# Linear-attention block of the hybrid kernel: PSUM bank layout of the gate matmuls, and accumulation flags and matmul order in the output and state sums

A Trainium2 kernel in Tile, reviewed for correctness before it was run.

## The reference

~~~python
import numpy as np
import jax
import jax.numpy as jnp
def _softmax(x, axis=-1):
    return jax.nn.softmax(x, axis=axis)
def _gelu(x):
    return jax.nn.gelu(x, approximate=True)
def _silu(x):
    return jax.nn.silu(x)
def _sigmoid(x):
    return jax.nn.sigmoid(x)
def _layernorm(x, axis=-1, eps=1e-05):
    m = jnp.mean(x, axis=axis, keepdims=True)
    v = jnp.var(x, axis=axis, keepdims=True)
    return (x - m) / jnp.sqrt(v + eps)
def _scatter_add(tgt, idx, src, axis=0):
    return tgt.at[idx].add(src)
def _segment_sum(src, seg, n):
    return jax.ops.segment_sum(src, seg, n)
kernel_name = 'mk_hybrid_d1_jaxref_r4_9d0803'
def setup_inputs(seed: int=0):
    np.random.seed(seed)
    _w = jnp.asarray
    def _L0_attn_a_setup():
        import jax, jax.numpy as jnp
        import numpy as np
        HIDDEN = 256
        NUM_HEADS = 16
        NUM_KV = 4
        HEAD_DIM = HIDDEN // NUM_HEADS
        GROUPS = NUM_HEADS // NUM_KV
        SCALE = HEAD_DIM ** 0.5
        key = jax.random.key(seed)
        ks = jax.random.split(key, 9)
        s = 0.02
        B, N = (4, 512)
        return {'x': jax.random.normal(ks[0], (B, N, HIDDEN), dtype=jnp.float32), 'Wq': jax.random.normal(ks[1], (HIDDEN, NUM_HEADS * HEAD_DIM), dtype=jnp.float32) * s, 'bq': jnp.zeros((NUM_HEADS * HEAD_DIM,), dtype=jnp.float32), 'Wk': jax.random.normal(ks[2], (HIDDEN, NUM_KV * HEAD_DIM), dtype=jnp.float32) * s, 'bk': jnp.zeros((NUM_KV * HEAD_DIM,), dtype=jnp.float32), 'Wv': jax.random.normal(ks[3], (HIDDEN, NUM_KV * HEAD_DIM), dtype=jnp.float32) * s, 'bv': jnp.zeros((NUM_KV * HEAD_DIM,), dtype=jnp.float32), 'Wo': jax.random.normal(ks[4], (NUM_HEADS * HEAD_DIM, HIDDEN), dtype=jnp.float32) * s, 'bo': jnp.zeros((HIDDEN,), dtype=jnp.float32)}
    _L0_attn_a_in = _L0_attn_a_setup()
    def _L0_attn_b_setup():
        import jax, jax.numpy as jnp
        import numpy as np
        B, N, EMBED, HEADS = (1, 512, 256, 16)
        HD = EMBED // HEADS
        BASE = 10000.0
        EPS = 1e-05
        def _rope(t):
            d = t.shape[-1]
            n = t.shape[-2]
            inv_freq = 1.0 / BASE ** (jnp.arange(0, d, 2, dtype=jnp.float32) / d)
            pos = jnp.arange(n, dtype=jnp.float32)
            ang = pos[:, None] * inv_freq[None, :]
            cos = jnp.concatenate([jnp.cos(ang), jnp.cos(ang)], axis=-1)
            sin = jnp.concatenate([jnp.sin(ang), jnp.sin(ang)], axis=-1)
            t1, t2 = (t[..., :d // 2], t[..., d // 2:])
            rot = jnp.concatenate([-t2, t1], axis=-1)
            return t * cos + rot * sin
        key = jax.random.key(seed)
        ks = jax.random.split(key, 7)
        s = EMBED ** (-0.5)
        return {'x': jax.random.normal(ks[0], (B, N, EMBED), dtype=jnp.float32), 'Wq': jax.random.normal(ks[1], (EMBED, EMBED), dtype=jnp.float32) * s, 'Wk': jax.random.normal(ks[2], (EMBED, EMBED), dtype=jnp.float32) * s, 'Wv': jax.random.normal(ks[3], (EMBED, EMBED), dtype=jnp.float32) * s, 'Wo': jax.random.normal(ks[4], (EMBED, EMBED), dtype=jnp.float32) * s, 'Wg1': jax.random.normal(ks[5], (EMBED, HD), dtype=jnp.float32) * s, 'Wg2': jax.random.normal(ks[6], (HD, EMBED), dtype=jnp.float32) * HD ** (-0.5), 'ln_w': jnp.ones((EMBED,), dtype=jnp.float32), 'ln_b': jnp.zeros((EMBED,), dtype=jnp.float32)}
    _L0_attn_b_in = _L0_attn_b_setup()
    def _L0_ffn_setup():
        import jax, jax.numpy as jnp
        import numpy as np
        B, S, DIM = (4, 1024, 256)
        BASE_COUPLING = 0.1
        NUM_CYCLES = 3
        def _gelu(x):
            return jax.nn.gelu(x, approximate=False)
        def _coupling_net(h, w1, b1, w2, b2, w3, b3, w4, b4):
            h = _gelu(h @ w1 + b1)
            h = _gelu(h @ w2 + b2)
            h = _gelu(h @ w3 + b3)
            return jax.nn.sigmoid(h @ w4 + b4)
        def _global_net(h, w1, b1, w2, b2, w3, b3):
            h = _gelu(h @ w1 + b1)
            h = _gelu(h @ w2 + b2)
            return jax.nn.sigmoid(h @ w3 + b3)
        def _twist(x):
            o_r, o_i, p_r, p_i = jnp.split(x, 4, axis=-1)
            return jnp.concatenate([p_r, -p_i, -o_r, o_i], axis=-1)
        key = jax.random.key(seed)
        ks = jax.random.split(key, 9)
        d = DIM
        def w(k, fan_in, fan_out):
            return jax.random.normal(k, (fan_in, fan_out), dtype=jnp.float32) / np.sqrt(fan_in).astype(np.float32)
        inp = {'x': jax.random.normal(ks[0], (B, S, d), dtype=jnp.float32)}
        cn_dims = [(d, d), (d, d // 2), (d // 2, d // 4), (d // 4, 1)]
        for i, (a, b) in enumerate(cn_dims):
            inp[f'cn_w{i + 1}'] = w(ks[1 + i], a, b)
            inp[f'cn_b{i + 1}'] = jnp.zeros((b,), dtype=jnp.float32)
        gc_dims = [(d, d // 2), (d // 2, d // 4), (d // 4, 1)]
        for i, (a, b) in enumerate(gc_dims):
            inp[f'gc_w{i + 1}'] = w(ks[5 + i], a, b)
            inp[f'gc_b{i + 1}'] = jnp.zeros((b,), dtype=jnp.float32)
        inp['adaptive_range'] = jnp.full((1,), 0.2, dtype=jnp.float32)
        return inp
    _L0_ffn_in = _L0_ffn_setup()
    _d = {'L0_attn_a_x': _L0_attn_a_in['x'], 'L0_attn_a_Wq': _L0_attn_a_in['Wq'], 'L0_attn_a_bq': _L0_attn_a_in['bq'], 'L0_attn_a_Wk': _L0_attn_a_in['Wk'], 'L0_attn_a_bk': _L0_attn_a_in['bk'], 'L0_attn_a_Wv': _L0_attn_a_in['Wv'], 'L0_attn_a_bv': _L0_attn_a_in['bv'], 'L0_attn_a_Wo': _L0_attn_a_in['Wo'], 'L0_attn_a_bo': _L0_attn_a_in['bo'], 'L0_attn_b_Wq': _L0_attn_b_in['Wq'], 'L0_attn_b_Wk': _L0_attn_b_in['Wk'], 'L0_attn_b_Wv': _L0_attn_b_in['Wv'], 'L0_attn_b_Wo': _L0_attn_b_in['Wo'], 'L0_attn_b_Wg1': _L0_attn_b_in['Wg1'], 'L0_attn_b_Wg2': _L0_attn_b_in['Wg2'], 'L0_attn_b_ln_w': _L0_attn_b_in['ln_w'], 'L0_attn_b_ln_b': _L0_attn_b_in['ln_b'], 'L0_ffn_cn_w1': _L0_ffn_in['cn_w1'], 'L0_ffn_cn_b1': _L0_ffn_in['cn_b1'], 'L0_ffn_cn_w2': _L0_ffn_in['cn_w2'], 'L0_ffn_cn_b2': _L0_ffn_in['cn_b2'], 'L0_ffn_cn_w3': _L0_ffn_in['cn_w3'], 'L0_ffn_cn_b3': _L0_ffn_in['cn_b3'], 'L0_ffn_cn_w4': _L0_ffn_in['cn_w4'], 'L0_ffn_cn_b4': _L0_ffn_in['cn_b4'], 'L0_ffn_gc_w1': _L0_ffn_in['gc_w1'], 'L0_ffn_gc_b1': _L0_ffn_in['gc_b1'], 'L0_ffn_gc_w2': _L0_ffn_in['gc_w2'], 'L0_ffn_gc_b2': _L0_ffn_in['gc_b2'], 'L0_ffn_gc_w3': _L0_ffn_in['gc_w3'], 'L0_ffn_gc_b3': _L0_ffn_in['gc_b3'], 'L0_ffn_adaptive_range': _L0_ffn_in['adaptive_range']}
    _x0 = _d['L0_attn_a_x']
    _d['L0_attn_a_x'] = jax.random.normal(jax.random.fold_in(jax.random.key(seed), 1), (2, 2048, 256), dtype=_x0.dtype)
    del _x0
    return _d
def reference(L0_attn_a_x, L0_attn_a_Wq, L0_attn_a_bq, L0_attn_a_Wk, L0_attn_a_bk, L0_attn_a_Wv, L0_attn_a_bv, L0_attn_a_Wo, L0_attn_a_bo, L0_attn_b_Wq, L0_attn_b_Wk, L0_attn_b_Wv, L0_attn_b_Wo, L0_attn_b_Wg1, L0_attn_b_Wg2, L0_attn_b_ln_w, L0_attn_b_ln_b, L0_ffn_cn_w1, L0_ffn_cn_b1, L0_ffn_cn_w2, L0_ffn_cn_b2, L0_ffn_cn_w3, L0_ffn_cn_b3, L0_ffn_cn_w4, L0_ffn_cn_b4, L0_ffn_gc_w1, L0_ffn_gc_b1, L0_ffn_gc_w2, L0_ffn_gc_b2, L0_ffn_gc_w3, L0_ffn_gc_b3, L0_ffn_adaptive_range):
    def _L0_attn_a_ref(x, Wq, bq, Wk, bk, Wv, bv, Wo, bo):
        import jax, jax.numpy as jnp
        import numpy as np
        HIDDEN = 256
        NUM_HEADS = 16
        NUM_KV = 4
        HEAD_DIM = HIDDEN // NUM_HEADS
        GROUPS = NUM_HEADS // NUM_KV
        SCALE = HEAD_DIM ** 0.5
        B, N, _ = x.shape
        q = x @ Wq + bq
        k = x @ Wk + bk
        v = x @ Wv + bv
        q = q.reshape(B, N, NUM_HEADS, HEAD_DIM).transpose(0, 2, 1, 3)
        q = q.reshape(B, NUM_KV, GROUPS, N, HEAD_DIM).transpose(0, 2, 1, 3, 4)
        k = k.reshape(B, N, NUM_KV, HEAD_DIM).transpose(0, 2, 1, 3)
        v = v.reshape(B, N, NUM_KV, HEAD_DIM).transpose(0, 2, 1, 3)
        scores = jnp.einsum('bghnd,bhsd->bghns', q, k)
        attn = jax.nn.softmax(scores / SCALE, axis=-1)
        out = jnp.einsum('bghns,bhsd->bghnd', attn, v)
        out = out.transpose(0, 3, 1, 2, 4).reshape(B, N, NUM_HEADS * HEAD_DIM)
        return out @ Wo + bo
    def _L0_attn_b_ref(x, Wq, Wk, Wv, Wo, Wg1, Wg2, ln_w, ln_b):
        import jax, jax.numpy as jnp
        import numpy as np
        B, N, EMBED, HEADS = (1, 512, 256, 16)
        HD = EMBED // HEADS
        BASE = 10000.0
        EPS = 1e-05
        def _rope(t):
            d = t.shape[-1]
            n = t.shape[-2]
            inv_freq = 1.0 / BASE ** (jnp.arange(0, d, 2, dtype=jnp.float32) / d)
            pos = jnp.arange(n, dtype=jnp.float32)
            ang = pos[:, None] * inv_freq[None, :]
            cos = jnp.concatenate([jnp.cos(ang), jnp.cos(ang)], axis=-1)
            sin = jnp.concatenate([jnp.sin(ang), jnp.sin(ang)], axis=-1)
            t1, t2 = (t[..., :d // 2], t[..., d // 2:])
            rot = jnp.concatenate([-t2, t1], axis=-1)
            return t * cos + rot * sin
        b, n, _ = x.shape
        q = jax.nn.silu(x @ Wq)
        k = jax.nn.silu(x @ Wk)
        v = x @ Wv
        split = lambda t: t.reshape(b, n, HEADS, HD).transpose(0, 2, 1, 3)
        q, k, v = (split(q), split(k), split(v))
        q = _rope(q)
        k = _rope(k)
        energy = jnp.einsum('bhnd,bhmd->bhnm', q, k)
        mask = jnp.tril(jnp.ones((n, n), dtype=energy.dtype))
        energy = energy * mask
        out = jnp.einsum('bhnm,bhmd->bhnd', energy, v)
        out = out.transpose(0, 2, 1, 3).reshape(b, n, EMBED)
        gate = jax.nn.sigmoid(x @ Wg1 @ Wg2)
        out = out * gate
        mu = out.mean(axis=-1, keepdims=True)
        var = ((out - mu) ** 2).mean(axis=-1, keepdims=True)
        out = (out - mu) / jnp.sqrt(var + EPS) * ln_w + ln_b
        return out @ Wo
    def _L0_ffn_ref(x, cn_w1, cn_b1, cn_w2, cn_b2, cn_w3, cn_b3, cn_w4, cn_b4, gc_w1, gc_b1, gc_w2, gc_b2, gc_w3, gc_b3, adaptive_range):
        import jax, jax.numpy as jnp
        import numpy as np
        B, S, DIM = (4, 1024, 256)
        BASE_COUPLING = 0.1
        NUM_CYCLES = 3
        def _gelu(x):
            return jax.nn.gelu(x, approximate=False)
        def _coupling_net(h, w1, b1, w2, b2, w3, b3, w4, b4):
            h = _gelu(h @ w1 + b1)
            h = _gelu(h @ w2 + b2)
            h = _gelu(h @ w3 + b3)
            return jax.nn.sigmoid(h @ w4 + b4)
        def _global_net(h, w1, b1, w2, b2, w3, b3):
            h = _gelu(h @ w1 + b1)
            h = _gelu(h @ w2 + b2)
            return jax.nn.sigmoid(h @ w3 + b3)
        def _twist(x):
            o_r, o_i, p_r, p_i = jnp.split(x, 4, axis=-1)
            return jnp.concatenate([p_r, -p_i, -o_r, o_i], axis=-1)
        global_context = x.mean(axis=1, keepdims=True)
        gf = _global_net(global_context, gc_w1, gc_b1, gc_w2, gc_b2, gc_w3, gc_b3)
        out = x
        for _ in range(NUM_CYCLES):
            tf = _coupling_net(out, cn_w1, cn_b1, cn_w2, cn_b2, cn_w3, cn_b3, cn_w4, cn_b4)
            combined = 0.7 * gf + 0.3 * tf
            coupling = BASE_COUPLING + adaptive_range * (combined - 0.5) * 2.0
            out = out + coupling * _twist(out)
        return out
    x = L0_attn_a_x
    x = x + _L0_attn_a_ref(_layernorm(x, axis=-1), L0_attn_a_Wq, L0_attn_a_bq, L0_attn_a_Wk, L0_attn_a_bk, L0_attn_a_Wv, L0_attn_a_bv, L0_attn_a_Wo, L0_attn_a_bo)
    x = x + _L0_ffn_ref(_layernorm(x, axis=-1), L0_ffn_cn_w1, L0_ffn_cn_b1, L0_ffn_cn_w2, L0_ffn_cn_b2, L0_ffn_cn_w3, L0_ffn_cn_b3, L0_ffn_cn_w4, L0_ffn_cn_b4, L0_ffn_gc_w1, L0_ffn_gc_b1, L0_ffn_gc_w2, L0_ffn_gc_b2, L0_ffn_gc_w3, L0_ffn_gc_b3, L0_ffn_adaptive_range)
    x = x + _L0_attn_b_ref(_layernorm(x, axis=-1), L0_attn_b_Wq, L0_attn_b_Wk, L0_attn_b_Wv, L0_attn_b_Wo, L0_attn_b_Wg1, L0_attn_b_Wg2, L0_attn_b_ln_w, L0_attn_b_ln_b)
    x = x + _L0_ffn_ref(_layernorm(x, axis=-1), L0_ffn_cn_w1, L0_ffn_cn_b1, L0_ffn_cn_w2, L0_ffn_cn_b2, L0_ffn_cn_w3, L0_ffn_cn_b3, L0_ffn_cn_w4, L0_ffn_cn_b4, L0_ffn_gc_w1, L0_ffn_gc_b1, L0_ffn_gc_w2, L0_ffn_gc_b2, L0_ffn_gc_w3, L0_ffn_gc_b3, L0_ffn_adaptive_range)
    return x
_drawn_inputs = setup_inputs
def setup_inputs(seed=0):
    import zlib
    import numpy as np
    out = dict(_drawn_inputs(seed))
    spreads = {'L0_attn_a_bq': (0.0, 0.8),
     'L0_attn_a_bk': (0.0, 0.8),
     'L0_attn_a_bv': (0.0, 0.1),
     'L0_attn_a_bo': (0.0, 0.1),
     'L0_attn_b_ln_w': (1.0, 0.2),
     'L0_attn_b_ln_b': (0.0, 0.1),
     'L0_ffn_cn_b1': (0.0, 0.8),
     'L0_ffn_cn_b2': (0.0, 0.8),
     'L0_ffn_cn_b3': (0.0, 0.8),
     'L0_ffn_gc_b1': (0.0, 0.8),
     'L0_ffn_gc_b2': (0.0, 0.8)}
    factors = {'L0_attn_a_Wq': 8.0,
     'L0_attn_a_Wk': 8.0,
     'L0_attn_a_Wv': 8.0,
     'L0_ffn_cn_w1': 4.834,
     'L0_ffn_cn_w2': 5.05,
     'L0_ffn_cn_w3': 3.992,
     'L0_ffn_cn_w4': 4.475,
     'L0_ffn_gc_w1': 8.0,
     'L0_ffn_gc_w2': 8.0,
     'L0_ffn_gc_w3': 3.377}
    for name, (base, spread) in spreads.items():
        noise = np.random.default_rng([zlib.crc32(name.encode()), seed]).standard_normal(out[name].shape)
        drawn = base * np.exp(spread * noise) if base else spread * noise
        out[name] = jnp.asarray(drawn.astype(out[name].dtype))
    for name, factor in factors.items():
        out[name] = (out[name] * factor).astype(out[name].dtype)
    return out
~~~

## The kernel before

This version failed with a data race:

~~~text
PsumBankConflict: PSUM bank conflict (core 0): PE WRITE(pgate0_1_22329) and the earlier PE WRITE(pgate0_1_22329) both use PSUM bank 5, partitions 0-31, and nothing orders them: the earlier instruction is PE instruction #8919 and engine PE is only synchronized with PE instructions through #8913. PSUM collision: two Tensor Engine matmuls from different row tiles (stationary operands at SBUF partitions 64 and 0, tiling mode 64x128) write the same PSUM bank quadrant (partitions 0-127 and 0-127) without ordering. The PE array runs different row tiles of one tiling mode concurrently; on trn2 this is NRT error 1004 (PSUM_COLLISION) at 4 or more fp32 columns per matmul and silently wrong sums at 1-2 columns. Order the two with a semaphore wait, or put them on different banks. (neuron-cc's scheduler fences such pairs, in a pass concourse does not run; Tile serializes the accesses to each PSUM bank.)
Prior Instruction I-22331 :  PE Matmult wait:S[DMAHW1_49]>=2256 out=[dt.float32@pgate0_1_22329_set+256:[[512, 128], [1, 256]]] in=[dt.float32@g10_22318_set+16384:[[256, 64], [1, 256]], dt.float32@b_wg2_21116_set+16512:[[256, 64], [1, 128]]] start_tensor_calc=True stop_tensor_calc=True tile_size=(64, 128) tile_position=(64, 0) 
[cut]
~~~

Parts that the change does not touch are left out, as marked.

~~~python
from contextlib import ExitStack
import numpy as np
import concourse.bass as bass
import concourse.tile as tile
from concourse import mybir
from concourse._compat import with_exitstack
F32 = mybir.dt.float32
F32R = mybir.dt.float32r
AF = mybir.ActivationFunctionType
ALU = mybir.AluOpType
AX = mybir.AxisListType
PSUM = bass.MemoryType.PSUM
P = 128
B, N, D = 2, 2048, 256
T = B * N
BLK = 512
NB = T // BLK
BPB = N // BLK
KB = N // P
HD = 16
KV = 4
G = 4
EPS = 1e-5
# ... lines 24 to 29 left out
_CONST, _NCONST = _columns(
# ... lines 31 to 35 left out
_WA, _NWA = _columns(
# ... lines 37 to 41 left out
_WF, _NWF = _columns(
    [
        ("w1", 2 * D), ("w2", 2 * P), ("w3", 64), ("w4", P), ("b1", 2), ("b2", 1), ("b3", 1), ("b4", 1),
        ("g1", 2 * P), ("g2", 64), ("g3", P), ("gb1", 1), ("gb2", 1), ("gb3", 1), ("range", 1),
    ]
)
_WB, _NWB = _columns(
    [
        ("wq", 2 * D), ("wk", 2 * D), ("wv", 2 * D), ("wo", 2 * D), ("wg1", 2 * HD), ("wg2", D),
        ("lnw", 2), ("lnb", 2),
    ]
# ... lines 53 to 64 left out
def tile_hybrid(ctx: ExitStack, tc: tile.TileContext, x: bass.AP, consts: bass.AP, wa_d: bass.AP, wf_d: bass.AP, wb_d: bass.AP, out: bass.AP):
    nc = tc.nc
    mm = nc.tensor.matmul
    keep = ctx.enter_context(tc.tile_pool(name="keep", bufs=1))
    small = keep.tile([P, _CONST["cos"][0]], F32, name="small")
    weights = {}
    xs = keep.tile([P, T // P, D], F32, name="xs")
    zq = keep.tile([P, 2, T], F32, name="zq")
# ... lines 73 to 82 left out
    def statistics(of, sb, name, eps=EPS):
        st = sb.tile([P, 4, 6], F32, tag="ln_st", name=f"st_{name}")
        mv = sb.tile([P, 4, 2], F32, tag="ln_mv", name=f"mv_{name}")
# ... lines 86 to 88 left out
        rs = sb.tile([P, 4], F32, tag="ln_rs", name=f"rs_{name}")
# ... lines 90 to 92 left out
    def normalize(z, of, sb, name, on_act=False):
        mv, rs = statistics(of, sb, name)
        if on_act:
            nb = sb.tile([P, 4], F32, tag="ln_nb", name=f"nb_{name}")
            nc.vector.scalar_tensor_tensor(nb, mv[:, :, 0], -1.0, rs, ALU.mult, ALU.mult)
        for t in range(4):
            if on_act:
                nc.scalar.activation(z[:, t, :], of(t), AF.Identity, bias=nb[:, t : t + 1], scale=rs[:, t : t + 1])
            else:
                nc.vector.tensor_scalar(z[:, t, :], of(t), mv[:, t, 0:1], rs[:, t : t + 1], ALU.subtract, ALU.mult)
    def turn(z, bank, evacuate):
        for c in range(2):
            tr = bank(c)
            for t in range(4):
                nc.tensor.transpose(tr[:, t * P : (t + 1) * P], z[:, t, c * P : (c + 1) * P], ident)
            evacuate(c, tr)
    def attention_a():
        with ExitStack() as st:
            hold = st.enter_context(tc.tile_pool(name="a_hold", bufs=1))
            qT = zq
            kP = [hold.tile([P, T], F32R, name=f"a_kP{p}") for p in range(2)]
            vA = hold.tile([P, T // P, P], F32, name="a_v")
            mrows = [[hold.tile([P, BLK], F32R, name=f"a_m{i}_{p}") for p in range(2)] for i in range(2)]
            pick = hold.tile([P, P], F32R, name="a_pick")
            wvb = hold.tile([P, _WA["wq"][0] - _WA["wv"][0]], F32, name="wvb")
            wk = hold.tile([P, 2, 64], F32, name="a_wk")
            wq = hold.tile([P, 2, D], F32, name="a_wq")
            wo = hold.tile([P, 2, D], F32, name="a_wo")
            bk = hold.tile([64, 1], F32, name="a_bk")
            bq = hold.tile([P, 2], F32, name="a_bq")
            bo = hold.tile([P, 2], F32, name="a_bo")
            bo_row = hold.tile([P, D], F32, name="a_bo_row")
            wv, bv = wvb[:, 0 : 2 * P].rearrange("p (c m) -> p c m", c=2), wvb[:, 2 * P :]
            sb = st.enter_context(tc.tile_pool(name="a_sb", bufs=2))
            dram = st.enter_context(tc.tile_pool(name="a_dram", bufs=2, space=bass.MemoryType.DRAM))
            pss = st.enter_context(tc.tile_pool(name="a_s", bufs=3, space=PSUM))
            psp = st.enter_context(tc.tile_pool(name="a_p", bufs=4, space=PSUM))
            pav = st.enter_context(tc.tile_pool(name="a_av", bufs=1, space=PSUM))
            def setup():
                wkb = sb.tile([P, 2 * P], F32, tag="pb", name="wkb", bufs=1)
                wqb = sb.tile([P, 2 * G * P], F32, tag="oc", name="wqb", bufs=1)
# ... lines 134 to 141 left out
            def rows():
                dbq = wa_d[:, slice(*_WA["bq"])].rearrange("p (m e) -> p m e", e=2)
                dwo = wa_d[:, slice(*_WA["wo"])].rearrange("p (m e d) -> p m e d", e=2, d=D)
                heads = [(32 * r, e, 64 * e + 16 * r) for r in range(KV) for e in range(2)]
                for r in range(KV):
                    nc.gpsimd.dma_start(bk[16 * r : 16 * r + 16, :], wa_d[32 * r : 32 * r + 16, slice(*_WA["bk"])])
                for of, e, to in heads:
                    nc.gpsimd.dma_start(bq[to : to + 16, :], dbq[of : of + 16, :, e])
                yield
                for of, e, to in heads:
                    nc.sync.dma_start(wo[to : to + 16, :, :], dwo[of : of + 16, :, e, :])
                nc.sync.dma_start(bo, wa_d[:, slice(*_WA["bo"])])
                db = sb.tile([P, 2, P], F32, tag="pb", name="a_db", bufs=1)
                for c in range(2):
                    nc.vector.tensor_scalar(db[:, c, :], ident, bo[:, c : c + 1], None, ALU.mult)
                pb = psp.tile([P, BLK], F32, tag="p", name="a_pb")
                mm(pb[:, 0:D], ones, db.rearrange("p c f -> p (c f)"), start=True, stop=True)
                nc.vector.tensor_copy(bo_row, pb[:, 0:D])
                yield
            def spread(to, of, queues):
                n = 0
                for r in range(KV):
                    for c, half in enumerate(of):
                        at = 64 * (r % 2) + 16 * c
                        queues[n % len(queues)].dma_start(
                            to[r // 2][at : at + 16, :].bitcast(F32), half[16 * r : 16 * r + 16, :]
                        )
                        n += 1
# ... lines 170 to 172 left out
            def load(j, ld, more):
                next(more, None)
                z = ld.tile([P, 4, D], F32, tag="z", name=f"z{j}")
                normalize(z, lambda t: xs[:, 4 * j + t, :], ld, f"a{j}")
                yield
                zb = ld.tile([P, 2, BLK], F32, tag="zb", name=f"zb{j}")
                turn(
                    z, lambda c: psp.tile([P, BLK], F32, tag="p", name=f"tr{j}_{c}"),
# ... lines 181 to 183 left out
                pk = psp.tile([P, BLK], F32, tag="p", name=f"pk{j}")
                for c in range(2):
                    mm(pk[0:64, :], wk[:, c, :], zb[:, c, :], start=(c == 0), stop=(c == 1))
                kf = ld.tile([64, BLK], F32, tag="kf", name=f"kf{j}", bufs=1)
                nc.scalar.activation(kf, pk[0:64, :], AF.Identity, bias=bk)
                kh = ld.tile([64, BLK], F32R, tag="kh", name=f"kh{j}", bufs=1)
# ... lines 190 to 196 left out
                for m in range(2):
                    pq = psp.tile([P, BLK], F32, tag="p", name=f"pq{j}_{m}")
                    for c in range(2):
                        mm(pq, wq[:, c, m * P : (m + 1) * P], zb[:, c, :], start=(c == 0), stop=(c == 1))
                    nc.scalar.activation(
                        qT[:, m, j * BLK : (j + 1) * BLK], pq, AF.Identity, bias=bq[:, m : m + 1]
                    )
                    yield
                pv = psp.tile([P, 4, P], F32, tag="p", name=f"pv{j}")
                for t in range(4):
                    for c in range(2):
                        mm(pv[:, t, :], zb[:, c, t * P : (t + 1) * P], wv[:, c, :], start=(c == 0), stop=(c == 1))
                nc.vector.tensor_tensor(
                    vA[:, 4 * j : 4 * j + 4, :], pv, bv.unsqueeze(1).to_broadcast([P, 4, P]), ALU.add
# ... lines 211 to 214 left out
            def project(u):
                j, g = units[u]
                if g % 2 == 0:
                    qf = qT[:, g // 2, j * BLK : (j + 1) * BLK]
                    qh = sb.tile([P, BLK], F32R, tag="qh", name=f"qh{u}", bufs=2)
                    nc.vector.tensor_copy(qh, qf)
                    ql = sb.tile([P, BLK], F32, tag="ql", name=f"ql{u}", bufs=2)
                    nc.gpsimd.tensor_tensor(ql, qf, qh.bitcast(F32), ALU.subtract)
                    halves[j] = qh.bitcast(F32), ql
                qP = [sb.tile([P, BLK], F32R, tag=f"qP{p}", name=f"qP{u}_{p}", bufs=3) for p in range(2)]
                rows_g = slice(64 * (g % 2), 64 * (g % 2) + 64)
                spread(qP, [t[rows_g, :] for t in halves[j] * 2], [nc.sync, nc.gpsimd] if u == 0 else [nc.sync])
                queries[u] = qP
            later = []
            def largest():
                for u, (j, g) in enumerate(units):
                    k0 = (j // BPB) * N
                    qP = queries[u]
                    mx = sb.tile([P, 4, KV, 4], F32, tag="mx", name=f"mx{u}")
                    def step(kb, qi, r):
                        s = pss.tile([P, BLK], F32, tag="s", name=f"s{u}_{kb}_{qi}_{r}")
                        row = slice(64 * (r % 2), 64 * (r % 2) + 64)
                        mm(
                            s, qP[r // 2][row, qi * P : (qi + 1) * P],
                            kP[r // 2][row, k0 + kb * BLK : k0 + (kb + 1) * BLK], start=True, stop=True,
                        )
                        nc.vector.tensor_reduce(mx[:, qi, r : r + 1, kb], s, AX.X, ALU.max)
# ... lines 242 to 246 left out
                    nm = sb.tile([P, 4, KV], F32, tag="nm", name=f"nm{u}")
                    nc.vector.tensor_reduce(nm, mx, AX.X, ALU.max, negate=True)
                    mt = sb.tile([P, 4, KV, 2], F32, tag="mt", name=f"mt{u}")
                    nc.vector.tensor_copy(mt[:, :, :, 0].bitcast(F32R), nm)
                    nc.vector.tensor_tensor(mt[:, :, :, 1], nm, mt[:, :, :, 0], ALU.subtract)
                    def turn_maxima(u=u, mt=mt):
                        pm = psp.tile([P, BLK], F32, tag="p", name=f"pm{u}")
# ... lines 254 to 257 left out
                        mr = sb.tile([2 * KV, BLK], F32, tag="mr", name=f"mr{u}", bufs=1)
# ... lines 259 to 267 left out
            def finish(u, av):
                j, g = units[u]
                m, e = g // 2, 64 * (g % 2)
                avs = sb.tile([P, BLK], F32, tag="avs", name=f"avs{u}")
                nc.scalar.copy(avs, av)
                if g == 0:
# ... lines 274 to 276 left out
                    outs[j] = [sb.tile([P, 2, BLK], F32, tag=t, name=f"{t}{j}", bufs=1) for t in ("oc", "sums")]
                oc, sums = outs[j]
                ds, dr = (dram.tile([KV, BLK], F32, tag=t, name=f"{t}{u}") for t in ("ds", "dr"))
                nc.sync.dma_start(ds, avs[16:P:32, :])
                rs = sb.tile([P, 16], F32, tag="rs", name=f"rs{u}")
# ... lines 282 to 297 left out
                if g == G - 1:
                    for t in range(4):
                        po = psp.tile([P, BLK], F32, tag="p", name=f"po{j}_{t}")
                        for h in range(2):
                            mm(po[:, 0:D], oc[:, h, t * P : (t + 1) * P], wo[:, h, :], start=(h == 0), stop=(h == 1))
                        nc.vector.tensor_tensor(xs[:, 4 * j + t, :], xs[:, 4 * j + t, :], po[:, 0:D], ALU.add)
                        yield
# ... lines 305 to 309 left out
            def spaced(gens, every):
                live, waiting, n = [], list(gens), 0
                while live or waiting:
                    if waiting and n % every == 0:
                        live.append(waiting.pop(0))
                    live = [g for g in live if next(g, "end") != "end"]
# ... lines 316 to 318 left out
            LEAD, ROUNDS = 64 + 16, 6
            loads = ExitStack()
            ld = loads.enter_context(tc.tile_pool(name="a_ld", bufs=2, side="right"))
# ... lines 322 to 330 left out
            for n, _ in enumerate(spaced((load(j, ld, iter(())) for j in range(BPB)), 3)):
                if n == ROUNDS - 1:
                    project(0)
                for _ in range(4):
                    if n >= ROUNDS and steps < 16 * ((n - ROUNDS + 1) // 3 + 1):
                        next(ahead)
                        steps += 1
# ... lines 338 to 348 left out
            def weigh(u, kb, es):
                for r in range(KV):
                    mm(
                        av[32 * r : 32 * r + 32, :], vA[:, units[u][0] // BPB * KB + kb, 32 * r : 32 * r + 32], es[r],
                        start=(kb == 0), stop=(kb == KB - 1),
                    )
            for u, kb in ((u, kb) for u in range(len(units)) for kb in range(KB)):
# ... lines 356 to 358 left out
                def score(r):
                    row = slice(64 * (r % 2), 64 * (r % 2) + 64)
                    t.append(psp.tile([P, BLK], F32, tag="p", name=f"p{u}_{kb}_{r}"))
                    mm(t[r], kP[r // 2][row, k0 : k0 + P], qP[r // 2][row, :], start=True, stop=False)
                def shift(r):
                    row = slice(64 * (r % 2), 64 * (r % 2) + 64)
                    mm(t[r], pick[row, :], mrow[r // 2][row, :], start=False, stop=True)
                def exp(r):
                    es.append(sb.tile([P, BLK], F32, tag="e", name=f"e{u}_{kb}_{r}", bufs=8))
                    nc.scalar.activation(es[r], t[r], AF.Exp, scale=1.0 / HD**0.5)
                ready = list(later)
                later.clear()
# ... lines 371 to 390 left out
                if last is not None:
                    if last[1] == 0:
                        av = pav.tile([P, BLK], F32, tag="av", name=f"av{last[0]}")
# ... lines 394 to 397 left out
                if kb > 1:
                    next(done, None)
                if kb == 4 and u + 2 < len(units):
                    project(u + 2)
                if kb % 2 == 0 and rest is not None and next(rest, "end") == "end":
                    rest = None
                    loads.close()
                    late = ctx.enter_context(tc.tile_pool(name="late", bufs=1, side="right"))
                    for n, (name, of) in enumerate((("wf", wf_d), ("wb", wb_d))):
                        weights[name] = late.tile([P, of.shape[1]], F32, name=name)
                        nc.sync.dma_start(weights[name], of)
                    for name in ("w4", "b3"):
                        at = slice(*_WF[name])
                        nc.sync.dma_start(weights["wf"][64:P, at], wf_d[0:64, at])
            weigh(*last)
            for _ in finish(last[0], av):
                pass
    def ffn_norm(n, j, sb, bank, part):
        z = sb.tile([P, 4, D], F32, tag="zt", name=f"zt{n}_{j}", bufs=2)
        normalize(z, lambda t: xs[:, 4 * j + t, :], sb, f"f{n}_{j}", on_act=True)
        yield
        turn(
            z, lambda c: bank(f"ztr{n}_{j}_{c}"),
            lambda c, tr: nc.scalar.activation(
                zq[:, c, j * BLK : (j + 1) * BLK], tr, AF.Copy, accum_out=part[:, c, j : j + 1]
# ... lines 423 to 425 left out
    def ffn(n, part, store, extra):
# ... lines 427 to 431 left out
        b1, b2 = view(wf, _WF, "b1"), view(wf, _WF, "b2")
        g1 = view(wf, _WF, "g1").rearrange("p (c m) -> p c m", c=2)
        g2, g3 = view(wf, _WF, "g2"), view(wf, _WF, "g3", 64)
        with ExitStack() as st:
            hold = st.enter_context(tc.tile_pool(name=f"f{n}_hold", bufs=1, reuse_waits="tile"))
            sb = st.enter_context(tc.tile_pool(name=f"f{n}_sb", bufs=3, reuse_waits="tile"))
            ps = st.enter_context(tc.tile_pool(name=f"f{n}_ps", bufs=8, space=PSUM, reuse_waits="tile"))
            def bank(name):
                return ps.tile([P, BLK], F32, tag="ps", name=name)
            hb4 = hold.tile([P, 1], F32, name=f"f{n}_hb4")
            nc.vector.tensor_scalar(hb4, view(wf, _WF, "b4"), 0.5, None, ALU.mult)
            hgb3 = hold.tile([P, 1], F32, name=f"f{n}_hgb3")
            nc.vector.tensor_scalar(hgb3, view(wf, _WF, "gb3"), 0.5, None, ALU.mult)
            beta = hold.tile([P, 1], F32, name=f"f{n}_beta")
            nc.vector.tensor_scalar(beta, view(wf, _WF, "range"), 0.3, sign, ALU.mult, ALU.mult)
            alphas = {}
            def norm(j):
                return ffn_norm(n, j, sb, bank, part)
            def context(b):
                t = f"f{n}_{b}"
                gm = hold.tile([P, 2], F32, name=f"gm{t}")
                nc.vector.tensor_reduce(gm, part[:, :, b * BPB : (b + 1) * BPB], AX.X, ALU.add)
                nc.vector.tensor_scalar(gm, gm, 1.0 / N, None, ALU.mult)
                p1 = bank(f"p1{t}")
                for c in range(2):
                    mm(p1[:, 0:1], g1[:, c, :], gm[:, c : c + 1], start=(c == 0), stop=(c == 1))
                h1 = hold.tile([P, 1], F32, name=f"gh1{t}")
                nc.scalar.activation(h1, p1[:, 0:1], AF.Gelu, bias=view(wf, _WF, "gb1"))
                yield
                p2 = bank(f"p2{t}")
                mm(p2[0:64, 0:1], g2, h1, start=True, stop=True)
                h2 = hold.tile([64, 1], F32, name=f"gh2{t}")
                nc.scalar.activation(h2, p2[0:64, 0:1], AF.Gelu, bias=view(wf, _WF, "gb2", 64))
                yield
                p3 = bank(f"p3{t}")
                mm(p3[:, 0:1], g3, h2, start=True, stop=True)
                tg = hold.tile([P, 1], F32, name=f"tg{t}")
                nc.scalar.activation(tg, p3[:, 0:1], AF.Tanh, bias=hgb3, scale=0.5)
                alphas[b] = hold.tile([P, 1], F32, name=f"alpha{t}")
                nc.vector.tensor_scalar(alphas[b], tg, 0.7, view(wf, _WF, "range"), ALU.mult, ALU.mult)
                nc.vector.tensor_scalar(alphas[b], alphas[b], 0.1, sign, ALU.add, ALU.mult)
                yield
            def cycle(i, pair):
# ... lines 475 to 477 left out
                a1 = [sb.tile([P, 2, BLK], F32, tag="a1", name=f"a1{t}_{e}", bufs=4) for e in range(2)]
                for e in range(2):
                    for m in range(2):
                        q1 = bank(f"q1{t}_{e}_{m}")
                        for c in range(2):
                            mm(q1, w1[:, c, m * P : (m + 1) * P], zs[e][:, c, :], start=(c == 0), stop=(c == 1))
                        nc.scalar.activation(a1[e][:, m, :], q1, AF.Gelu, bias=b1[:, m : m + 1])
                yield
                a2 = [sb.tile([P, BLK], F32, tag="a2", name=f"a2{t}_{e}", bufs=4) for e in range(2)]
                for e in range(2):
                    q2 = bank(f"q2{t}_{e}")
                    for c in range(2):
                        mm(q2, w2[:, c, :], a1[e][:, c, :], start=(c == 0), stop=(c == 1))
                    nc.scalar.activation(a2[e], q2, AF.Gelu, bias=b2)
                yield
                q3 = bank(f"q3{t}")
                for e in range(2):
                    mm(q3[64 * e : 64 * e + 64, :], w3, a2[e], start=True, stop=True)
                a3 = sb.tile([P, BLK], F32, tag="a3", name=f"a3{t}", bufs=2)
                nc.scalar.activation(a3, q3, AF.Gelu, bias=b3)
                yield
                q4 = [bank(f"q4{t}_{e}") for e in range(2)]
                for e in range(2):
                    row = slice(64 * e, 64 * e + 64)
                    mm(q4[e], w4[row, :], a3[row, :], start=True, stop=True)
                for e in range(2):
                    tt = sb.tile([P, BLK], F32, tag="tt", name=f"tt{t}_{e}")
                    nc.scalar.activation(tt, q4[e], AF.Tanh, bias=hb4, scale=0.5)
                    cs = sb.tile([P, BLK], F32, tag="cs", name=f"cs{t}_{e}")
                    nc.vector.tensor_scalar(cs, tt, beta, alphas[js[e] // BPB], ALU.mult, ALU.add)
                    z = zs[e]
                    t0 = sb.tile([P, BLK], F32, tag="t0", name=f"t0{t}_{e}")
                    t1 = sb.tile([P, BLK], F32, tag="t1", name=f"t1{t}_{e}")
# ... lines 511 to 517 left out
                for e in range(2):
                    j = js[e]
                    for h in range(2):
                        tr = bank(f"tr{t}_{e}_{h}")
                        for q in range(2):
                            at = slice((2 * h + q) * P, (2 * h + q + 1) * P)
                            for c in range(2):
                                nc.tensor.transpose(tr[:, q * D + c * P : q * D + (c + 1) * P], zs[e][:, c, at], ident)
                        half = tokens(j)[:, 2 * h : 2 * h + 2, :]
                        nc.vector.tensor_tensor(half, half, tr.rearrange("p (q d) -> p q d", q=2), ALU.add)
                    if store:
                        s0 = (j % BPB) * BLK
# ... lines 530 to 536 left out
            else:
                work = [context(0), cycle(0, 0), context(1)] + [cycle(0, pair) for pair in range(1, NB // 2)]
            work += [extra(bank)]
            _staggered(work + [cycle(i, pair) for i in (1, 2) for pair in range(NB // 2)])
    class LinearAttention:
        pass
    def linear_setup(la, hold):
        wb = weights["wb"]
        la.part = hold.tile([P, 2, NB], F32, name="b_part")
        la.rope = hold.tile([P, 2, N], F32, name="rope")
        nc.sync.dma_start(la.rope.rearrange("p a n -> p (a n)"), consts[:, _CONST["cos"][0] :])
        la.wg1 = hold.tile([P, 2, 32], F32, name="b_wg1")
        la.wg2 = hold.tile([P, D], F32, name="b_wg2")
        la.wo = hold.tile([P, 2, D], F32, name="b_wo")
        la.shift = hold.tile([P, D], F32, name="b_shift")
        la.veo = [hold.tile([P, 2 * (D + HD)], F32, name=f"b_veo{i}") for i in range(3)]
        for t in [la.wg1, la.wg2] + la.veo:
            nc.gpsimd.memset(t, 0.0)
        for g in range(4):
            nc.sync.dma_start(la.wg2[32 * g : 32 * g + HD, :], wb_d[0:HD, slice(*_WB["wg2"])])
        nc.gpsimd.tensor_copy(la.wg1[:, :, 0:HD], view(wb, _WB, "wg1").rearrange("p (c m) -> p c m", c=2))
    def linear_weights(la, hold, bank):
# ... lines 559 to 561 left out
        sg = hold.tile([P, 1], F32, name="b_sg")
        nc.vector.tensor_reduce(sg, const("rot"), AX.X, ALU.add, negate=True)
        nc.vector.tensor_scalar(la.rope[:, 1, :], la.rope[:, 1, :], sg, None, ALU.mult)
        lb = hold.tile([P, 2, P], F32, name="b_lb")
# ... lines 566 to 568 left out
        yield
        pw = bank("b_pw")
        for c in range(2):
            mm(pw[:, 0:D], mean_w, la.wo[:, c, :], start=(c == 0), stop=(c == 1))
        for c in range(2):
            mm(pw[:, D : 2 * D], lb[:, c, :], wo[:, c, :], start=(c == 0), stop=(c == 1))
        nc.vector.tensor_copy(la.shift, pw[:, D : 2 * D])
        nc.vector.tensor_tensor(la.wo, la.wo, pw[:, 0:D].unsqueeze(1).to_broadcast([P, 2, D]), ALU.subtract)
        yield
    def attention_b(la):
# ... lines 579 to 583 left out
        with ExitStack() as st:
            sb = st.enter_context(tc.tile_pool(name="b_sb", bufs=2, reuse_waits="tile"))
            ps = st.enter_context(tc.tile_pool(name="b_ps", bufs=7, space=PSUM, reuse_waits="tile"))
            ps_state = st.enter_context(tc.tile_pool(name="b_state", bufs=1, space=PSUM, reuse_waits="tile"))
            sums = ps_state.tile([P, B, 2, P], F32, name="b_sums")
            states = [None] * B
            def bank(name):
                return ps.tile([P, BLK], F32, tag="ps", name=name)
            def project(w, z, name, evacuate):
                for m in range(2):
                    p = bank(f"p{name}_{m}")
                    for c in range(2):
                        mm(p, w[:, c, m * P : (m + 1) * P], z[:, c, :], start=(c == 0), stop=(c == 1))
                    evacuate(m, p)
            def by_tokens(z, w, h, name):
                p = bank(f"p{name}_{h}")
                for q in range(2):
                    t = 2 * h + q
                    for c in range(2):
                        mm(
                            p[:, q * D : (q + 1) * D], z[:, c, t * P : (t + 1) * P], w[:, c, :],
                            start=(c == 0), stop=(c == 1),
                        )
                return p
            def rotate(a, n0, name):
                c, s = (la.rope[:, i, n0 : n0 + BLK].unsqueeze(1).to_broadcast([P, 2, BLK]) for i in range(2))
                r = sb.tile([P, 2, BLK], F32, tag=f"rot{name[0]}", name=f"rot{name}")
                nc.gpsimd.tensor_tensor(r, a, c, ALU.mult)
                t = sb.tile([P, 2, BLK], F32, tag="swap", name=f"swap{name}")
# ... lines 613 to 616 left out
            def block(j):
                b, i = j // BPB, j % BPB
                n0 = i * BLK
                zt = sb.tile([P, 4, D], F32, tag="zt", name=f"bzt{j}")
                normalize(zt, lambda t: xs[:, 4 * j + t, :], sb, f"b{j}", on_act=True)
                nc.gpsimd.tensor_tensor(
                    tokens(j), tokens(j), la.shift.unsqueeze(1).to_broadcast([P, 4, D]), ALU.add
                )
                yield
                z = sb.tile([P, 2, BLK], F32, tag="z", name=f"bz{j}", bufs=1)
                turn(zt, lambda c: bank(f"bztr{j}_{c}"), lambda c, tr: nc.scalar.copy(z[:, c, :], tr))
                yield
                qs = sb.tile([P, 2, BLK], F32, tag="qs", name=f"qs{j}", bufs=1)
                project(wq, z, f"q{j}", lambda m, p: nc.scalar.activation(qs[:, m, :], p, AF.Silu))
                q = rotate(qs, n0, f"q{j}")
                yield
                ks = sb.tile([P, 2, BLK], F32, tag="ks", name=f"ks{j}", bufs=1)
                project(wk, z, f"k{j}", lambda m, p: nc.scalar.activation(ks[:, m, :], p, AF.Silu))
                k = rotate(ks, n0, f"k{j}")
                yield
                pg = bank(f"pg{j}")
                for h in range(2):
                    for c in range(2):
                        at = 32 * (2 * h + c)
                        mm(
                            pg[at : at + 32, 0 : BLK // 2], la.wg1[:, c, :], z[:, c, h * BLK // 2 : (h + 1) * BLK // 2],
                            start=True, stop=True,
                        )
                g1 = sb.tile([P, BLK // 2], F32, tag="g1", name=f"g1{j}", bufs=1)
                nc.scalar.copy(g1, pg[:, 0 : BLK // 2])
                v = sb.tile([P, 4, D], F32, tag="v", name=f"bv{j}")
                def values(h):
                    p = by_tokens(z, wv, h, f"v{j}")
                    nc.scalar.copy(v[:, 2 * h : 2 * h + 2, :].rearrange("p t d -> p (t d)"), p)
                values(0)
                gate = sb.tile([P, 2, BLK], F32, tag="gate", name=f"gate{j}")
                pgate = [bank(f"pgate{j}_{m}") for m in range(2)]
                for m, h in ((0, 0), (1, 1), (1, 0), (0, 1)):
                    row = slice(64 * h, 64 * h + 64)
                    mm(
                        pgate[m][:, h * BLK // 2 : (h + 1) * BLK // 2], la.wg2[row, m * P : (m + 1) * P], g1[row, :],
                        start=True, stop=True,
                    )
                for m in range(2):
                    nc.scalar.activation(gate[:, m, :], pgate[m], AF.Tanh, scale=0.5)
                yield
                values(1)
                kt = sb.tile([P, 4, D], F32, tag="kt", name=f"kt{j}", bufs=1)
                for h in range(2):
                    pt = bank(f"pt{j}_{h}")
                    for t in range(2):
                        at = slice((2 * h + t) * P, (2 * h + t + 1) * P)
                        for c in range(2):
                            nc.tensor.transpose(pt[:, t * D + c * P : t * D + (c + 1) * P], k[:, c, at], ident)
                    nc.scalar.copy(kt[:, 2 * h : 2 * h + 2, :].rearrange("p t d -> p (t d)"), pt)
                yield
                og = sb.tile([P, 2, BLK], F32, tag="og", name=f"og{j}", bufs=1)
                qeo, ens = {}, {}
                def ready(t):
                    tok = slice(t * P, (t + 1) * P)
                    qeo[t] = sb.tile([P, 2, 2, P], F32, tag="qeo", name=f"qeo{j}_{t}", bufs=3)
                    for e, name in enumerate(("even", "odd")):
                        nc.scalar.activation(qeo[t][:, :, e, :], q[:, :, tok], AF.Copy, scale=const(name))
                    to = la.veo[(4 * j + t) % 3].rearrange("p (e y) -> p e y", e=2)[:, :, 0:D]
                    nc.scalar.copy(
                        to.rearrange("p e (h x) -> p e h x", x=32)[:, :, :, 0:HD],
                        v[:, t, :].rearrange("p (h e x) -> p e h x", e=2, x=HD),
                    )
                def energies(t):
                    tok = slice(t * P, (t + 1) * P)
                    if t < 3:
                        ready(t + 1)
                    pes = [bank(f"pe{j}_{t}_{w}") for w in range(4)]
                    for c in range(2):
                        for w in range(4):
                            row = slice(32 * w, 32 * w + 32)
                            mm(
                                pes[w][:, 2 * c * P : (2 * c + 2) * P], k[row, c, tok], qeo[t][row, c, :, :],
                                start=True, stop=True,
                            )
                    ens[t] = [sb.tile([P, 4, P], F32, tag="en", name=f"en{j}_{t}_{w}", bufs=8) for w in range(4)]
                    for w in range(4):
                        nc.vector.tensor_tensor(
                            ens[t][w], pes[w].rearrange("p (h n) -> p h n", h=4),
                            const("triu").unsqueeze(1).to_broadcast([P, 4, P]), ALU.mult,
                        )
                def output(t):
                    tok = slice(t * P, (t + 1) * P)
                    en, state = ens.pop(t), states[b]
                    po = bank(f"bpo{j}_{t}")
                    if state is not None:
                        for c in range(2):
                            mm(
                                po[:, c * P : (c + 1) * P], state[:, c, :], q[:, c, tok],
                                start=True, stop=False, skip_group_check=True,
                            )
                    for c in range(2):
                        for w in range(4):
                            d0 = c * P + 32 * w
                            for e in range(2):
                                mm(
                                    po[32 * w : 32 * w + 32, c * P : (c + 1) * P],
                                    la.veo[(4 * j + t) % 3][:, e * D + d0 : e * D + d0 + 32], en[w][:, 2 * c + e, :],
                                    start=(state is None and e == 0), stop=(e == 1), skip_group_check=True,
                                )
                    nc.vector.scalar_tensor_tensor(
                        og[:, :, tok], gate[:, :, tok], 1.0, po[:, 0 : 2 * P].rearrange("p (c m) -> p c m", c=2),
                        ALU.add, ALU.mult,
                    )
                def learn(t):
                    if i == BPB - 1 and t == 3:
                        return
                    for c in range(2):
                        cs = slice(c * P, (c + 1) * P)
                        mm(
                            sums[:, b, c, :], kt[:, t, cs], v[:, t, cs],
                            start=(i == 0 and t == 0), stop=True, skip_group_check=True,
                        )
                    states[b] = sb.tile([P, 2, P], F32, tag="state", name=f"state{j}_{t}", bufs=3)
                    nc.vector.tensor_tensor(
                        states[b], sums[:, b, :, :], const("diag").unsqueeze(1).to_broadcast([P, 2, P]), ALU.mult
                    )
                ready(0)
                yield
                for t in range(4):
                    energies(t)
                    yield
                    output(t)
                    learn(t)
                pw = [by_tokens(og, la.wo, 0, f"w{j}")]
                pog = []
                for h in range(2):
                    pog.append(bank(f"pog{j}_{h}"))
                    for t in range(2):
                        at = slice((2 * h + t) * P, (2 * h + t + 1) * P)
                        for c in range(2):
                            nc.tensor.transpose(pog[h][:, t * D + c * P : t * D + (c + 1) * P], og[:, c, at], ident)
                _, rs = statistics(
# ... lines 755 to 762 left out
                yield
                yield from ffn_norm(1, j, sb, bank, la.part)
            work, live, n = [block(j) for j in range(NB)], [], 0
            while live or work:
                if work and n % 5 == 0:
                    live.append(work.pop(0))
                live = [g for g in live if next(g, "end") != "end"]
                n += 1
    attention_a()
    with ExitStack() as st:
        hold = st.enter_context(tc.tile_pool(name="b_hold", bufs=1, reuse_waits="tile"))
        la = LinearAttention()
        part = hold.tile([P, 2, NB], F32, name="f_part")
        linear_setup(la, hold)
        ffn(0, part, False, lambda bank: linear_weights(la, hold, bank))
        attention_b(la)
        ffn(1, la.part, True, lambda bank: iter(()))
def _constants():
    f = np.arange(P)
# ... lines 782 to 821 left out
def kernel(**inputs):
# ... lines 823 to 844 left out
    wf = {
        "w1": _rows(f["cn_w1"]), "w2": _rows(f["cn_w2"]), "w3": f["cn_w3"],
        "w4": np.broadcast_to(f["cn_w4"], (64, P)),
        "b1": _column(f["cn_b1"]), "b2": f["cn_b2"][:, None], "b3": f["cn_b3"][:, None], "b4": everywhere(f["cn_b4"]),
        "g1": _rows(f["gc_w1"]), "g2": f["gc_w2"], "g3": np.broadcast_to(f["gc_w3"], (64, P)),
        "gb1": f["gc_b1"][:, None], "gb2": f["gc_b2"][:, None], "gb3": everywhere(f["gc_b3"]),
        "range": everywhere(f["adaptive_range"]),
    }
    wb = {
        "wq": _rows(b["Wq"]), "wk": _rows(b["Wk"]), "wv": _rows(b["Wv"]), "wo": _rows(b["Wo"]),
        "wg1": _rows(b["Wg1"]), "wg2": b["Wg2"], "lnw": _column(b["ln_w"]), "lnb": _column(b["ln_b"]),
    }
    arrays = {
# ... lines 858 to 862 left out
    }
    nc = bacc.Bacc("TRN2", target_bir_lowering=False, num_devices=1)
    args = [
        nc.dram_tensor(name, v.shape, mybir.dt.from_np(v.dtype), kind="ExternalInput").ap() for name, v in arrays.items()
    ]
    args.append(nc.dram_tensor("out", (B, N, D), F32, kind="ExternalOutput").ap())
# ... lines 869 to 873 left out
~~~

## The change

The gate projection now gives each token half its own PSUM bank, so both matmuls into a bank come from the same 64-row tile of the PE array, and two activations scatter the halves back into `gate`. The output accumulation clears a bank's written bits once, at its first matmul (once per partition quadrant when there is no carried state), and lets later column groups overwrite or add by those bits. The running key-value sums of both batches share one bank, and only the very first matmul into it clears the bits. The even/odd loop now lies outside the loop over column tiles, so neighbouring matmuls land in different column tiles.

~~~diff
--- before.py
+++ after.py
@@ -649,17 +649,16 @@
                     p = by_tokens(z, wv, h, f"v{j}")
                     nc.scalar.copy(v[:, 2 * h : 2 * h + 2, :].rearrange("p t d -> p (t d)"), p)
                 values(0)
                 gate = sb.tile([P, 2, BLK], F32, tag="gate", name=f"gate{j}")
-                pgate = [bank(f"pgate{j}_{m}") for m in range(2)]
-                for m, h in ((0, 0), (1, 1), (1, 0), (0, 1)):
-                    row = slice(64 * h, 64 * h + 64)
-                    mm(
-                        pgate[m][:, h * BLK // 2 : (h + 1) * BLK // 2], la.wg2[row, m * P : (m + 1) * P], g1[row, :],
-                        start=True, stop=True,
-                    )
+                pgate = [bank(f"pgate{j}_{h}").rearrange("p (m n) -> p m n", m=2) for h in range(2)]
                 for m in range(2):
-                    nc.scalar.activation(gate[:, m, :], pgate[m], AF.Tanh, scale=0.5)
+                    for h in range(2):
+                        row = slice(64 * h, 64 * h + 64)
+                        mm(pgate[h][:, m, :], la.wg2[row, m * P : (m + 1) * P], g1[row, :], start=True, stop=True)
+                for h in range(2):
+                    half = gate[:, :, h * BLK // 2 : (h + 1) * BLK // 2]
+                    nc.scalar.activation(half, pgate[h], AF.Tanh, scale=0.5)
                 yield
                 values(1)
                 kt = sb.tile([P, 4, D], F32, tag="kt", name=f"kt{j}", bufs=1)
                 for h in range(2):
@@ -707,18 +706,18 @@
                     if state is not None:
                         for c in range(2):
                             mm(
                                 po[:, c * P : (c + 1) * P], state[:, c, :], q[:, c, tok],
-                                start=True, stop=False, skip_group_check=True,
+                                start=(c == 0), stop=False, skip_group_check=True,
                             )
                     for c in range(2):
-                        for w in range(4):
-                            d0 = c * P + 32 * w
-                            for e in range(2):
+                        for e in range(2):
+                            for w in range(4):
+                                d0 = c * P + 32 * w
                                 mm(
                                     po[32 * w : 32 * w + 32, c * P : (c + 1) * P],
                                     la.veo[(4 * j + t) % 3][:, e * D + d0 : e * D + d0 + 32], en[w][:, 2 * c + e, :],
-                                    start=(state is None and e == 0), stop=(e == 1), skip_group_check=True,
+                                    start=(state is None and c == e == 0), stop=(e == 1), skip_group_check=True,
                                 )
                     nc.vector.scalar_tensor_tensor(
                         og[:, :, tok], gate[:, :, tok], 1.0, po[:, 0 : 2 * P].rearrange("p (c m) -> p c m", c=2),
                         ALU.add, ALU.mult,
@@ -729,9 +728,9 @@
                     for c in range(2):
                         cs = slice(c * P, (c + 1) * P)
                         mm(
                             sums[:, b, c, :], kt[:, t, cs], v[:, t, cs],
-                            start=(i == 0 and t == 0), stop=True, skip_group_check=True,
+                            start=(j == t == c == 0), stop=True, skip_group_check=True,
                         )
                     states[b] = sb.tile([P, 2, P], F32, tag="state", name=f"state{j}_{t}", bufs=3)
                     nc.vector.tensor_tensor(
                         states[b], sums[:, b, :, :], const("diag").unsqueeze(1).to_broadcast([P, 2, P]), ALU.mult
~~~

## The check

The check is the build for the chip, then a run in the instruction-level simulator with its race detector on. The run must end, and the outputs must be finite and agree with the reference within bounds. The ways it can end:

A. it passes
B. a data race: two accesses to the same memory (SBUF, PSUM or DRAM) that nothing orders, a PSUM bank conflict among them
C. a semaphore race: a wait that different increments can meet, or an increment or clear that is not ordered with a wait and can change what the wait sees
D. deadlock or hang: instructions wait on each other for ever, whether the build finds the cycle, the simulator stops, or the run times out
E. NaN or inf turns up in an output or on the way
F. wrong values: finite, but they differ from the reference by more than the check allows
G. a read of memory that was never written or still holds another tile's data, or an access out of bounds
H. the build refuses the kernel: no space, an operand or instruction that the hardware rules do not allow, or a check of the builder such as low-precision accumulation
I. the chip stops the program with an error

## The review, before the run

**Gate banks (the place of the earlier conflict).** `pgate[h]` is one bank, viewed as `[P, 2, 256]`. The order is (m0,h0), (m0,h1), (m1,h0), (m1,h1). Bank 0 is written only from `row = slice(0, 64)` and bank 1 only from rows 64–127, so no bank sees two row tiles. The second `start=True` in a bank clears written bits but not data, and the first group is already complete.

Shapes agree: stationary `[64,128]`, moving `[64,256]`, output `[128,256]`. `half = gate[:, :, 256h:256h+256]` and `pgate[h]` are both `[P, 2, 256]`, with m as the feature half and h as the token half. That is the layout that `gate[:, :, tok]` reads later. Two slots of `ps` are live, as before, and first written in the same order.

**Other row tiles after that point, not yet reached by the failed run.** `energies` uses rows 32w into `pes[w]`. Both values of c go to the same bank from the same row tile, and the four w have four banks. `output`, `learn`, `by_tokens` and the transposes contract over all 128 partitions. When a slot is reused, the new writer waits for the ACT or DVE reader, which itself waited for the old PE writes.

**Output accumulation with a carried state.** The c=0 matmul has `start=(c == 0)` and M=128, so it clears the bits of all four quadrants of the bank. The c=1 matmul has no start, finds clear bits on columns 128–255, and overwrites. The sixteen `veo` matmuls then add. The old flags cleared c=0's bits when c=1 started, which would have dropped the state term of c=0.

**Output accumulation without a state (j=0 and j=4, t=0).** `c == e == 0` holds for every w, so each quadrant is cleared once. For each quadrant, (0,1) adds, (1,0) overwrites clear bits and (1,1) adds. Column tiles of one bank may run together; all have row position 0.

**State sums.** `sums` is 2·2·128 fp32 = 512 columns, exactly one bank. `j == t == c == 0` is true for one matmul of the run. c=1 and later batch 1 (first at j=4) land on clear bits and overwrite; everything else adds. The whole-bank clear is what the Trainium skill, "PSUM — Partial Sum Buffer", states for a first matmul, and it lists this one-start idiom for disjoint columns. Same-bank accesses of one tensor are serialised, so the start stays first and the DVE read of `sums[:, b]` is ordered with the next write.

**Pipeline order.** A block performs its last `learn` on call 11 and its first `output` on call 8. Blocks start five rounds apart, so block j+1 reads the state at round 13 at the earliest, after block j's round 11. `veo[(4j+t) % 3]` is rewritten by the next block's `ready(0)` at round 11; its last reader was `output(1)` at round 9. `state` with three buffers suffices.

**Layout of `veo`.** The odd half sits at offset 272 and is read from 256 + d0, so odd heads fall in columns 16–31 of each window and the rest is zero from the memset. Swapping e and w changes only the order of the matmuls across column tiles; within each quadrant it is as before.

**Reads of unwritten bytes.** `po[:, 0:2P]` and `sums[:, b]` are fully written before DVE reads them. A matmul without start on clear bits reads nothing.

**Build.** **Flags.** The gate matmuls have start and stop both set; the flag patterns that leave normal grouping carry `skip_group_check=True`.

**Least trust.** The no-start first writes in `po` (c=1) and `sums` (c=1, b=1) deserve the least. They are right only if the clear covers the full bank, and if a no-start matmul over a former tile's bytes does not count as a read. Next comes the unseen tail of the block (`statistics` on `pog`), whose values no shown run has confirmed.

Chances: A 0.73, B 0.07, C 0.01, D 0.02, E 0.02, F 0.09, G 0.04, H 0.02, I 0.00.

Forecast: A

## The result

The version passed the check. It also gave the right result on a Trainium2 chip.

## Why

**Gate banks.** The earlier run decides this place. Its detector named two PE writes into `pgate0_1`: the earlier one had its stationary operand at partition 64, the later one at partition 0, and nothing ordered them. In the old order `((0, 0), (1, 1), (1, 0), (0, 1))`, bank `pgate[1]` took h=1 and then h=0, so two row tiles shared a bank.

The new code writes `pgate[h][:, m, :]` from `la.wg2[row, ...]` with `row = slice(64 * h, 64 * h + 64)`. Bank h therefore sees only row tile h. Neighbouring matmuls still alternate between row tiles, but into different banks. With the index back on m, the loops would bring the conflict back.

The layout follows the change. `half = gate[:, :, h * BLK // 2 : (h + 1) * BLK // 2]` and `pgate[h]` are both `[P, 2, 256]`, so `gate[:, :, tok]` reads what it read before.

**Output with a carried state.** The c=0 state matmul covers all 128 partitions with `start=(c == 0)` and clears the bits of the whole bank. The c=1 matmul finds clear bits on columns 128–255 and overwrites. All sixteen `veo` matmuls then add.

With the old `start=True` on both, c=1 would clear the bits of columns 0–127. The first `veo` matmuls there would overwrite, and the state term for c=0 would be lost. The earlier run stopped at block 0's gate, before any output, so that loss was not run.

**Output without a state.** This is t=0 of j=0 and j=4. `c == e == 0` clears each 32-partition quadrant once, because w selects the quadrant. In each quadrant (c=0, e=1) adds, (1, 0) overwrites and (1, 1) adds. A start at c=0 for both values of e would drop the even heads of the c=0 half. The old `e == 0` would have been harmless here: c=0 is complete before c=1 starts, and a clear leaves data alone.

**State sums.** `sums` is B·2·128 = 512 fp32 columns, one bank, and the only tile shown in its pool. `start=(j == t == c == 0)` is true once. Columns of (b=0, c=1) and of b=1 stay clear until their first matmul, which overwrites; later ones add.

The old start at both values of c would clear c=0's bits at t=0, so the t=1 matmul would replace the first token tile instead of adding. The part that matters is `c == 0`. A second clear at j=4 would do no harm, since batch 0's last sum precedes it in code order. Neither variant was run.

**Order between blocks.** Counting a block's calls from 0, `output(0)` and `learn(0)` fall on call 8 and `learn(3)` on call 11. `n % 5 == 0` starts block j+1 five rounds later, so its first output comes at round 13 of block j, after round 11. The slot `veo[(4 * j + 1) % 3]` is rewritten by the next block's `ready(0)` at round 11, and its last reader was `output(1)` at round 9.

**What stays open.** No run separates the gate change from the flag changes, or the swap of the e and w loops from the rest. By the per-quadrant clearing that the Trainium skill gives in "PSUM — Partial Sum Buffer", the swap changes no result: within each quadrant the order of the matmuls is as before. The pass does not show that it was needed.

## On a chip

A simulator pass leaves open whether the chip's written bits and row-tile concurrency behave as modelled; the Trainium skill, "PSUM — Partial Sum Buffer", says a mistake in those bits raises no error and shows only in a comparison with a reference. For this version the chip run gave the right result, so the question is answered for that run.

## The review in hindsight

The forecast of A was right. The deciding steps were "no bank sees two row tiles" for the gate and the walk through the three start conditions, which gave one clear per bank and quadrant before each open accumulation. The two places named as least trusted, the no-start first writes in `po` and `sums`, held in the simulator and on the chip.

One step is loose: "Same-bank accesses of one tensor are serialised, so the start stays first". The earlier failure shows that two PE writes to one bank can have no wait between them: "engine PE is only synchronized with PE instructions through #8913". Between PE writes, what keeps the start first is program order on the engine, with every row position at 0 in `po` and `sums`. Had two row tiles met in those banks, that sentence would have hidden the conflict. The review did check the row positions for `po`, and for `learn` by its 128-partition contraction, so the conclusion stands.

## What to carry to other kernels

When matmuls contract over fewer than 128 partitions, list for each PSUM bank the start partitions of the stationary operands; two different ones with no wait between them can collide even on one engine. When accumulation groups that are open at once share a bank, clear once per bank and quadrant at the first matmul and let disjoint columns begin without a start, as here with `skip_group_check=True`. Ask of each later start whether any group already begun in that bank, in the quadrants which the start writes, still has to add: if one has, the clear drops its partial sum, on a chip without an error.
